# The zero operand of the PSUM-preparing, warm-up and filler matmuls: its dtype and how it is filled at kernel start

A Trainium2 kernel in raw Bass, reviewed for correctness before it was run.

## The reference

~~~python
import numpy as np
import jax
import jax.numpy as jnp
def _softmax(x, axis=-1):
    return jax.nn.softmax(x, axis=axis)
def _gelu(x):
    return jax.nn.gelu(x, approximate=True)
def _silu(x):
    return jax.nn.silu(x)
def _sigmoid(x):
    return jax.nn.sigmoid(x)
def _layernorm(x, axis=-1, eps=1e-05):
    m = jnp.mean(x, axis=axis, keepdims=True)
    v = jnp.var(x, axis=axis, keepdims=True)
    return (x - m) / jnp.sqrt(v + eps)
def _scatter_add(tgt, idx, src, axis=0):
    return tgt.at[idx].add(src)
def _segment_sum(src, seg, n):
    return jax.ops.segment_sum(src, seg, n)
kernel_name = 'mk_cond_resid_d2_seqx_r4_ea204d'
def setup_inputs(seed: int=0):
    np.random.seed(seed)
    _w = jnp.asarray
    def _rec_inputs():
        import jax
        import jax.numpy as jnp
        _rk = jax.random.key(seed)
        x = -0.000125 + 0.9999 * jax.random.normal(jax.random.fold_in(_rk, 1), (16, 256, 512), jnp.float32)
        _lenS = 256 - jax.random.randint(jax.random.fold_in(_rk, 7), (16,), 0, max(1, 256 // 4) + 1, jnp.int32)
        _lenS2 = 256 - jax.random.randint(jax.random.fold_in(_rk, 8), (16,), 0, max(1, 256 // 4) + 1, jnp.int32)
        cond_2048 = 0.000782532 + 0.100527 * jax.random.normal(jax.random.fold_in(_rk, 11), (16, 512), jnp.float32)
        return (x, cond_2048)
    x, cond_2048 = _rec_inputs()
    def _L0_cond_setup():
        import jax, jax.numpy as jnp
        import numpy as np
        key = jax.random.key(seed)
        k1, k2 = jax.random.split(key)
        B, T, C, K = (4, 1024, 512, 4)
        x = jax.random.normal(k1, (B, T, C), dtype=jnp.float32)
        w = jax.random.normal(k2, (K, 1, C), dtype=jnp.float32) * 0.1
        return {'x': x, 'w': w}
    _L0_cond_all = _L0_cond_setup()
    _L0_cond_in = {k: v for k, v in _L0_cond_all.items() if k in ()}
    del _L0_cond_all
    def _L1_cond_setup():
        import jax, jax.numpy as jnp
        import numpy as np
        B, T, D = (16, 128, 512)
        key = jax.random.key(seed)
        k0, k1, k2, k3 = jax.random.split(key, 4)
        scale = 1.0 / np.sqrt(D)
        return {'initial_state': jax.random.normal(k0, (B, D), jnp.float32), 'inputs': jax.random.normal(k1, (B, T, D), jnp.float32), 'W_ih': jax.random.normal(k2, (D, 3 * D), jnp.float32) * scale, 'W_hh': jax.random.normal(k3, (D, 3 * D), jnp.float32) * scale, 'b_ih': jnp.zeros((3 * D,), jnp.float32), 'b_hh': jnp.zeros((3 * D,), jnp.float32)}
    _L1_cond_all = _L1_cond_setup()
    _L1_cond_in = {k: v for k, v in _L1_cond_all.items() if k in ('W_ih', 'W_hh', 'b_ih', 'b_hh')}
    del _L1_cond_all
    return {'x': x, 'cond_2048': cond_2048, 'L1_cond_W_ih': _L1_cond_in['W_ih'], 'L1_cond_W_hh': _L1_cond_in['W_hh'], 'L1_cond_b_ih': _L1_cond_in['b_ih'], 'L1_cond_b_hh': _L1_cond_in['b_hh']}
def reference(x, cond_2048, L1_cond_W_ih, L1_cond_W_hh, L1_cond_b_ih, L1_cond_b_hh):
    import jax
    import jax.numpy as jnp
    def _L0_cond_ref(x, w):
        import jax, jax.numpy as jnp
        import numpy as np
        K = w.shape[0]
        C = x.shape[-1]
        y = jax.lax.conv_general_dilated(x, w, window_strides=(1,), padding=[(K - 1, 0)], dimension_numbers=('NHC', 'HIO', 'NHC'), feature_group_count=C)
        return y
    def _L1_cond_ref(initial_state, inputs, W_ih, W_hh, b_ih, b_hh):
        import jax, jax.numpy as jnp
        import numpy as np
        B, T, D = (16, 128, 512)
        def cell(h, x):
            gi = x @ W_ih + b_ih
            gh = h @ W_hh + b_hh
            i_r, i_z, i_n = jnp.split(gi, 3, axis=-1)
            h_r, h_z, h_n = jnp.split(gh, 3, axis=-1)
            r = jax.nn.sigmoid(i_r + h_r)
            z = jax.nn.sigmoid(i_z + h_z)
            n = jnp.tanh(i_n + r * h_n)
            h_new = (1.0 - z) * n + z * h
            return (h_new, h_new)
        xs = jnp.swapaxes(inputs, 0, 1)
        _, hs = jax.lax.scan(cell, initial_state, xs)
        return jnp.swapaxes(hs, 0, 1)
    x = x + _L0_cond_ref(x, cond_2048[:, None, :])
    x = x + _L1_cond_ref(cond_2048, x, L1_cond_W_ih, L1_cond_W_hh, L1_cond_b_ih, L1_cond_b_hh)
    return x
_drawn_inputs = setup_inputs
def setup_inputs(seed=0):
    import zlib
    import numpy as np
    out = dict(_drawn_inputs(seed))
    spreads = {'L1_cond_b_ih': (0.0, 0.1), 'L1_cond_b_hh': (0.0, 0.1)}
    factors = {}
    for name, (base, spread) in spreads.items():
        noise = np.random.default_rng([zlib.crc32(name.encode()), seed]).standard_normal(out[name].shape)
        drawn = base * np.exp(spread * noise) if base else spread * noise
        out[name] = jnp.asarray(drawn.astype(out[name].dtype))
    for name, factor in factors.items():
        out[name] = (out[name] * factor).astype(out[name].dtype)
    return out
~~~

## The kernel before

This version passed the check below.

~~~python
import concourse.bass as bass
from concourse import mybir
from contextlib import ExitStack
F32 = mybir.dt.float32
BF16 = mybir.dt.bfloat16
ALU = mybir.AluOpType
ACT = mybir.ActivationFunctionType
P = 128
J, C, D = 4, 4, 32
B, T, F = 16, 256, 512
K = 16
CB = C * B
H = 2
CH = C // H
HB = CH * B
G = 2 * CH
TB = 16
NB = T // TB
BANDED = range(1, C)
NQ = P // G
W2 = 2 * TB
LONG = [(a, min(a + W2, T)) for a in range(W2 + TB, T, W2)]
KEEP = 144
LAP = K - 1 + W2
QT = 4
NT = TB // QT
TAPS = 3 * K
FEW = 4
WARM = 6
LATE = 22
IDLE = {0: 5, 1: 3}
M2 = T // 2
RZ, IN, END = CH * D, 3 * CH * D, 4 * CH * D
Q = 3
THIN = 245
STORES = [(n * TB, (n + 1) * TB) for n in range(NB - 1)] + [(T - 16, T - 8), (T - 8, T - 2), (T - 2, T - 1)]
def build(nc, x, cond, w_ih, w_hh, b_ih, b_hh, out):
    assert J * D == P
    ctx = ExitStack()
    with ctx:
        def sb(name, shape, dt=F32):
            return ctx.enter_context(nc.sbuf_tensor(name, shape, dt))
        def pb(name, n=512):
            return ctx.enter_context(nc.psum_tensor(name, [P, n], F32))
        def sem(name):
            return ctx.enter_context(nc.semaphore(name))
        def halves(name):
            return [sem(f"{name}{f}") for f in range(H)]
        x1 = sb("x1", [P, C, KEEP * B])
        xs = sb("xs", [P, C, TB * B])
        xw = {c: sb(f"xw{c}", [P, NQ, 2, B]) for c in BANDED}
        tz = {c: sb(f"tz{c}", [P, NQ, G * K]) for c in BANDED}
        xb = [sb(f"xb{k}", [P, C, LAP * B]) for k in range(2)]
        cpad = sb("cpad", [P, C, TAPS])
        eye = sb("eye", [P, P])
        wih = sb("wih", [P, C, 3 * C, P])
        whh = sb("whh", [P, C, 4 * F])
        cnd = sb("cnd", [P, C, B])
        bih = sb("bih", [P, 3 * C])
        bhh = sb("bhh", [P, 3 * C])
        bcol = sb("bcol", [P, H, 4, CH])
        bc = sb("bc", [P, H, END])
        pre = sb("pre", [P, B])
        zeros = sb("zeros", [P, 512], BF16)
        gt = sb("gt", [P, H, G, D])
        gn = sb("gn", [P, 2, 2, H, CH, B, 2])
        rz = sb("rz", [P, H, 2, HB, 2])
        an = sb("an", [P, H, HB, 2])
        zcp = sb("zcp", [P, H, 2 * CH, B, 2])
        nzh = sb("nzh", [P, H, 2 * CH, B, 2])
        hp = sb("hp", [P, 2, 2 * C + 1, B, 2])
        pg = [[pb(f"pg{q}{f}") for f in range(H)] for q in range(Q)]
        pcv = [pb(f"pcv{q}") for q in range(2)]
        scratch = nc.dram_tensor("taps", (P, C, TAPS), F32)
        s_cnd = sem("s_cnd")
        s_small = sem("s_small")
        s_xs = sem("s_xs")
        s_wih = [sem(f"s_wih{c}") for c in range(C)]
        s_whh = [sem(f"s_whh{c}") for c in range(C)]
        s_whn = sem("s_whn")
        s_xw = {c: sem(f"s_xw{c}") for c in BANDED}
        s_xe = sem("s_xe")
        s_early = sem("s_early")
        s_xb = [[sem(f"s_xb{k}{c}") for c in range(C)] for k in range(len(LONG))]
        s_scr = sem("s_scr")
        s_tz = {c: sem(f"s_tz{c}") for c in BANDED}
        s_out = [sem(f"s_out{k}") for k in range(len(STORES))]
        s_zero = sem("s_zero")
        s_clear = sem("s_clear")
        s_cp = sem("s_cp")
        s_band = sem("s_band")
        s_bits = sem("s_bits")
        s_bcol = sem("s_bcol")
        s_bc = sem("s_bc")
        s_first = sem("s_first")
        s_eye = sem("s_eye")
        s_dg = sem("s_dg")
        s_c3 = sem("s_c3")
        s_ev = sem("s_ev")
        s_long = sem("s_long")
        s_cv = sem("s_cv")
        s_x1 = sem("s_x1")
        s_seed = halves("s_seed")
        s_gi = halves("s_gi")
        s_tin = halves("s_tin")
        s_gh = halves("s_gh")
        s_trz = halves("s_trz")
        s_tn = halves("s_tn")
        s_rz = halves("s_rz")
        s_zc = halves("s_zc")
        s_zh = halves("s_zh")
        s_an = halves("s_an")
        s_n = halves("s_n")
        s_h = halves("s_h")
        s_o = sem("s_o")
        s_last = sem("s_last")
        s_fin = halves("s_fin")
        block = ctx.enter_context(nc.Block())
        def h_of(t, c):
            return hp[:, (t + 1) % 2, 1:, :, 1].rearrange("p (c u) b -> p u c b", u=2)[:, 0, c]
        def diagonal(lag):
            return xb[0][:, :, :].rearrange("p c n -> p (c n)")[:, lag * P:(lag + 1) * P]
        def chunks(a):
            return a.rearrange("p (c b) -> p c b", b=B)
        def x1_of(c, a, b):
            return x1[:, c, a % KEEP * B:(a % KEEP + b - a) * B]
        def window(k):
            return xb[k % 2]
        def products(t):
            def until(t):
                n = C * (t + 1) if t <= THIN else C * (THIN + 1) + (C - 1) * (t - THIN)
                return 2 * H * C + min(n, H * C * (M2 - 2))
            return range(until(t - 1), until(t))
        def inputs(t):
            if t == 0:
                return range(2, 4)
            if t < T - 6:
                return range(t + 3, t + 4)
            return range(t + 2, min(t + 3, T)) if t > T - 6 else range(0)
        def share(total, steps, t):
            a, b = steps
            return range(total * min(max(t - a, 0), b - a) // (b - a), total * min(max(t + 1 - a, 0), b - a) // (b - a))
        ROUNDS = {1: 4, 2: 6, 3: 9}
        TURNED = {1: (5, 7), 2: (7, 9), 3: (10, 12)}
        EARLY = (1, 12)
        SPANS = [(a - W2 - 4, a - 4) for a, _ in LONG]
        BAND = {1: 0, 2: 2, 3: 4}
        WINDOWS = {1: (1, 3), 2: (3, 5), 3: (5, 7)}
        PIECES = 4
        FIRST = [(lag, c) for lag in range(FEW) for c in range(C - 1)]
        REST = [(lag, c) for lag in range(K) for c in range(C - 1)]
        EVERY = [(lag, c) for c in range(C) for lag in range(K)]
        def arriving(k, c):
            at = SPANS[k][0] + W2 // C * c
            return (at - 3, at - 1) if k == c == 0 else (at - 6, at - 2)
        @block.sync
        def _(sp):
            def band(c, g):
                if c == BANDED[0] and g == 0:
                    sp.wait_ge(s_scr, 16)
                    sp.wait_ge(s_band, len(BANDED))
                sp.dma_start(tz[c][W2 * g:W2 * (g + 1), :, g * K:(g + 1) * K],
                             bass.AP(scratch, (g * C + c) * TAPS, [[1, W2], [G * C * TAPS, NQ], [1, K]])
                             ).then_inc(s_tz[c], 16)
            def load(c, q):
                i, g = divmod(q, G)
                sp.dma_start(xw[c][W2 * g:W2 * (g + 1), :, i, :],
                             x[:, c, TB * i * B:(TB * i + W2) * B].rearrange("(p e) (w b) -> e w p b", e=G, b=B)[g]
                             ).then_inc(s_xw[c], 16)
            def load_long(k, c, i):
                a, b = LONG[k]
                if i == c == k == 0:
                    sp.wait_ge(s_c3, 1)
                if i == c == 0 and k == 1:
                    sp.wait_ge(s_early, K)
                if i == 0 and k >= 2:
                    sp.wait_ge(s_long, len(EVERY) * (k - 2) + K * (c + 1))
                n = (K - 1 + b - a) * B
                at, to = n * i // PIECES, n * (i + 1) // PIECES
                first = (a - K + 1) * B
                sp.dma_start(window(k)[:, c, at:to], x[:, c, first + at:first + to]).then_inc(s_xb[k][c], 16)
            def store(k, c):
                a, b = STORES[k]
                sp.wait_ge(s_o, b)
                sp.dma_start(out[:, c, a * B:b * B], x1_of(c, a, b)).then_inc(s_out[k], 16)
            sp.dma_start(cnd[:, :, :], cond).then_inc(s_cnd, 16)
            sp.dma_start(xs[:, :, :], x[:, :, 0:TB * B]).then_inc(s_xs, 16)
            for c in range(C):
                sp.dma_start(wih[:, c, :, :], w_ih[:, c, :, :]).then_inc(s_wih[c], 16)
            for c in range(C):
                sp.dma_start(whh[:, c, F:], w_hh[:, c, :]).then_inc(s_whh[c], 16)
            sp.wait_ge(s_whh[C - 2], 16)
            sp.dma_start(xb[1][:, 0, :], x[:, 0, B:(W2 + TB) * B]).then_inc(s_xe, 16)
            for t in range(T):
                sp.wait_ge(s_h[0], t + 1)
                for c in BANDED:
                    if t == BAND[c]:
                        for g in range(G):
                            band(c, g)
                    for q in share(2 * G, WINDOWS[c], t):
                        load(c, q)
                for k in range(len(LONG)):
                    for c in range(C):
                        for i in share(PIECES, arriving(k, c), t):
                            load_long(k, c, i)
                for k, (a, b) in enumerate(STORES[:NB - 1]):
                    for c in share(C, (b, b + C), t):
                        store(k, c)
                for k, (a, b) in enumerate(STORES[NB - 1:-1], NB - 1):
                    if b == t:
                        sp.wait_ge(s_o, b)
                        sp.dma_start(out[:, :, a * B:b * B], x1_of(slice(None), a, b)).then_inc(s_out[k], 16)
            a, b = STORES[-1]
            sp.wait_ge(s_o, b)
            sp.dma_start(out[:, :, a * B:b * B], x1_of(slice(None), a, b)).then_inc(s_out[len(STORES) - 1], 16)
            sp.wait_ge(s_o, T)
            sp.dma_start(out[:, 0:CH, (T - 1) * B:], x1_of(slice(0, CH), T - 1, T)).then_inc(s_fin[0], 16)
            sp.wait_ge(s_last, 1)
            sp.dma_start(out[:, CH:, (T - 1) * B:], x1_of(slice(CH, C), T - 1, T)).then_inc(s_fin[1], 16)
            for k in range(len(STORES)):
                sp.wait_ge(s_out[k], 16 * (C if k < NB - 1 else 1))
            for f in range(H):
                sp.wait_ge(s_fin[f], 16)
        @block.gpsimd
        def _(pool):
            pool.memset(cpad[:, :, :], 0.0).then_inc(s_cp, 1)
            pool.memset(eye[:, :], 1.0).then_inc(s_eye, 1)
            pool.wait_ge(s_eye, 1)
            pool.affine_select(eye[:, :], eye[:, :], [[-1, P]], ALU.is_equal, 0.0, base=0,
                               channel_multiplier=1).then_inc(s_eye, 1)
            pool.wait_ge(s_cnd, 16)
            pool.wait_ge(s_cp, 1)
            pool.tensor_copy(cpad[:, :, K:2 * K], cnd[:, :, :]).then_inc(s_cp, 1)
            pool.wait_ge(s_cp, 2)
            pool.tensor_scalar(cpad[:, :, 2 * K - 1:2 * K], cpad[:, :, 2 * K - 1:2 * K], 1.0, None,
                               ALU.add).then_inc(s_cp, 1)
            pool.memset(an[:, :, :, :], 0.0).then_inc(s_zero, 1)
            pool.memset(rz[:, :, :, :, :], 0.0).then_inc(s_zero, 1)
            pool.memset(zcp[:, :, :, :, :], 0.0).then_inc(s_zero, 1)
            pool.memset(nzh[:, :, :, :, :], 0.0).then_inc(s_zero, 1)
            pool.wait_ge(s_bc, H)
            for c in BANDED:
                pool.memset(tz[c][:, :, :], 0.0).then_inc(s_band, 1)
            def add_out(t):
                for f in range(H):
                    pool.wait_ge(s_h[f], t + 2)
                o = x1_of(slice(None), t, t + 1)
                pool.tensor_tensor(o, o, h_of(t, slice(None)), ALU.add).then_inc(s_o, 1)
            for t in range(T):
                for f in range(H):
                    pool.wait_ge(s_rz[f], t + 1)
                    pool.wait_ge(s_h[f], t + 1)
                    pool.tensor_tensor(nzh[:, f, ::2, :, 1], chunks(rz[:, f, 1, :, 1]),
                                       h_of(t - 1, slice(f * CH, (f + 1) * CH)),
                                       ALU.mult).then_inc(s_zh[f], 1)
                    if f == 0 and t:
                        add_out(t - 1)
            pool.wait_ge(s_h[0], T + 1)
            o = x1_of(slice(0, CH), T - 1, T)
            pool.tensor_tensor(o, o, h_of(T - 1, slice(0, CH)), ALU.add).then_inc(s_o, 1)
        @block.tensor
        def _(pe):
            def product(q):
                m, f, c = q // (H * C), q // C % H, q % C
                if m < 2 and f == 0:
                    pe.wait_ge(s_wih[c], 16)
                if m < 2 and c < C - 1:
                    pe.wait_ge(s_first, len(FIRST))
                if c == 0:
                    pe.wait_ge(s_seed[f], m + 1)
                    if FEW <= 2 * m < TB:
                        pe.wait_ge(s_first, len(FIRST) + len(REST))
                    elif TB <= 2 * m < LONG[0][0]:
                        pe.wait_ge(s_x1, NT * len(BANDED))
                        pe.wait_ge(s_early, K)
                    elif 2 * m >= LONG[0][0]:
                        pe.wait_ge(s_long, len(EVERY) * sum(a <= 2 * m for a, _ in LONG))
                for j in range(J):
                    i = pe.matmul(pg[m % Q][f][D * j:D * (j + 1), RZ:END], x1_of(c, 2 * m, 2 * m + 2),
                                  wih[:, c, :, :].rearrange("p (g k) (j d) -> p j g k d", g=3, j=J)
                                  [:, j, :, f * CH:(f + 1) * CH],
                                  start=False, stop=True, skip_group_check=True)
                if c == C - 1:
                    i.then_inc(s_gi[f], 1)
            def recur(t, f, c):
                for j in range(J):
                    i = pe.matmul(pg[t // 2 % Q][f][D * j:D * (j + 1), 0:IN],
                                  hp[:, t % 2, 2 * c + 1 - t % 2:2 * c + 3 - t % 2, :, 1].rearrange("p u b -> p (u b)"),
                                  whh[:, c, 0:3 * F].rearrange("p (g j f n) -> p j f g n", g=3, j=J, f=H)[:, j, f],
                                  start=False, stop=True, skip_group_check=True)
                return i
            def recur_first(f, c):
                hh = hp[:, 0, 2 * c + 1:2 * c + 3, :, 1].rearrange("p u b -> p (u b)")
                for j in range(J):
                    o = pg[0][f][D * j:D * (j + 1), :]
                    pe.matmul(o[:, RZ:IN], hh,
                              whh[:, c, F:3 * F].rearrange("p (g j f n) -> p j f g n", g=2, j=J, f=H)[:, j, f],
                              start=False, stop=True, skip_group_check=True)
                    i = pe.matmul(o[:, 0:RZ], hh,
                                  whh[:, c, 3 * F:].rearrange("p (j f n) -> p j f n", j=J, f=H)[:, j, f],
                                  start=False, stop=True, skip_group_check=True)
                return i
            def turn(c, r):
                k = c - BANDED[0]
                if r == 0:
                    pe.wait_ge(s_xw[c], 128)
                    pe.wait_ge(s_tz[c], 64)
                    if k >= 2:
                        pe.wait_ge(s_x1, NT * (k - 1))
                for j in range(J):
                    i = pe.matmul(pcv[k % 2][D * j:D * (j + 1), r * G * K:(r + 1) * G * K],
                                  xw[c][:, j * NQ // J + r, :, :].rearrange("p i b -> p (i b)"),
                                  tz[c][:, j * NQ // J + r, :], start=True, stop=True)
                if r == NQ // J - 1:
                    i.then_inc(s_cv, 1)
            def tap(lag, w, begin=False):
                return pe.matmul(pcv[0][:, lag * B:TB * B], w, xs[:, C - 1, 0:(TB - lag) * B],
                                 start=begin, stop=lag == K - 1, skip_group_check=True)
            pe.wait_ge(s_clear, 1)
            for q in range(Q):
                for f in range(H):
                    pe.matmul(pg[q][f][:, :], zeros[:, 0:P], zeros[:, :], start=True, stop=True).then_inc(s_bits, 1)
            for _ in range(WARM):
                pe.matmul(pcv[0][:, :], zeros[:, 0:P], zeros[:, :], start=True, stop=True)
            pe.wait_ge(s_xs, 16)
            pe.wait_ge(s_eye, 2)
            tap(0, eye[:, :], True)
            for lag in range(K):
                pe.wait_ge(s_dg, lag + 1)
                i = tap(lag, diagonal(lag))
            i.then_inc(s_c3, 1)
            for c in range(C):
                if c == C - 1:
                    pe.wait_ge(s_ev, 1)
                for m in range(2):
                    for f in range(H):
                        product((m * H + f) * C + c)
            pe.wait_ge(s_tin[0], 1)
            pe.wait_ge(s_tin[1], 1)
            for f in range(H):
                pe.wait_ge(s_h[f], 1)
            for c in range(C):
                pe.wait_ge(s_whh[c], 16)
                if c < C - 1:
                    pe.wait_ge(s_whn, c + 1)
                for f in range(H):
                    if c < C - 1:
                        recur(0, f, c)
                    else:
                        recur_first(f, c).then_inc(s_gh[f], 1)
                for _ in range(IDLE.get(c, 0)):
                    pe.matmul(pcv[0][:, :], zeros[:, 0:P], zeros[:, :], start=True, stop=True)
            pe.wait_ge(s_whn, C)
            for q in products(0):
                product(q)
            for t in range(1, T):
                m = t // 2
                pe.wait_ge(s_h[0], t + 1)
                recur(t, 0, 0)
                recur(t, 0, 1)
                if t % 2 == 0:
                    pe.wait_ge(s_tin[1], m + 1)
                recur(t, 1, 0)
                pe.wait_ge(s_h[1], t + 1)
                recur(t, 0, 2)
                recur(t, 0, 3).then_inc(s_gh[0], 1)
                recur(t, 1, 1)
                recur(t, 1, 2)
                recur(t, 1, 3).then_inc(s_gh[1], 1)
                if t % 2:
                    pe.wait_ge(s_tin[0], min(m + 2, M2))
                for c in range(C):
                    for q in products(t)[c:c + 1]:
                        product(q)
                    for e, at in ROUNDS.items():
                        for r in range(2 * c, 2 * c + 2):
                            if t == at:
                                turn(e, r)
        @block.scalar
        def _(act):
            def seed(m, f):
                if m < Q:
                    act.wait_ge(s_bits, 2 * Q)
                    act.wait_ge(s_bc, H)
                else:
                    act.wait_ge(s_tn[f], 2 * (m - Q) + 2)
                act.activation(pg[m % Q][f][:, 0:END], bc[:, f, :], ACT.Copy).then_inc(s_seed[f], 1)
            act.dma_start(bih[:, :], b_ih).then_inc(s_small, 16)
            act.dma_start(bhh[:, :], b_hh).then_inc(s_small, 16)
            act.wait_ge(s_cp, 3)
            act.dma_start(scratch[:, :, :], cpad[:, :, :]).then_inc(s_scr, 16)
            act.wait_ge(s_eye, 2)
            act.wait_ge(s_cnd, 16)
            for lag in range(K):
                act.activation(diagonal(lag), eye[:, :], ACT.Copy, scale=cnd[:, C - 1, K - 1 - lag:K - lag]).then_inc(s_dg, 1)
            for m in range(Q):
                for f in range(H):
                    seed(m, f)
            act.wait_ge(s_c3, 1)
            act.activation(x1[:, C - 1, 0:TB * B], pcv[0][:, 0:TB * B], ACT.Copy).then_inc(s_ev, 1)
            act.activation(pre[:, :], cnd[:, 0, :], ACT.Sigmoid)
            for c in range(C):
                act.wait_ge(s_whh[c], 16)
                act.activation(whh[:, c, 0:F], whh[:, c, 3 * F:], ACT.Copy).then_inc(s_whn, 1)
            act.wait_ge(s_zero, 4)
            for t in range(T):
                u = slice(t % 2 * B, (t % 2 + 1) * B)
                for f in range(H):
                    act.wait_ge(s_trz[f], t + 1)
                    act.activation(rz[:, f, :, :, 1].rearrange("p g (c b) -> p (g c) b", b=B), gt[:, f, :, u],
                                   ACT.Sigmoid).then_inc(s_rz[f], 1)
                    act.activation(zcp[:, f, ::2, :, 1], gt[:, f, CH:, u],
                                   ACT.Sigmoid, scale=-1.0).then_inc(s_zc[f], 1)
                    act.wait_ge(s_an[f], t + 1)
                    act.activation(nzh[:, f, ::2, :, 0], chunks(an[:, f, :, 1]), ACT.Tanh).then_inc(s_n[f], 1)
                if t % 2 and t // 2 + Q < M2:
                    for f in range(H):
                        seed(t // 2 + Q, f)
        @block.vector
        def _(dve):
            def first(q):
                lag, c = FIRST[q]
                if lag:
                    dve.wait_ge(s_first, q - (C - 1) + 1)
                a, b = lag, FEW
                o = x1[:, c, a * B:b * B]
                dve.scalar_tensor_tensor(o, xs[:, c, (a - lag) * B:(b - lag) * B], cnd[:, c, K - 1 - lag:K - lag],
                                         o if lag else xs[:, c, a * B:b * B], ALU.mult, ALU.add).then_inc(s_first, 1)
            def rest(q):
                lag, c = REST[q]
                if lag:
                    dve.wait_ge(s_first, len(FIRST) + q - (C - 1) + 1)
                a, b = max(FEW, lag), TB
                o = x1[:, c, a * B:b * B]
                dve.scalar_tensor_tensor(o, xs[:, c, (a - lag) * B:(b - lag) * B], cnd[:, c, K - 1 - lag:K - lag],
                                         o if lag else xs[:, c, a * B:b * B], ALU.mult, ALU.add).then_inc(s_first, 1)
            def long(k, q):
                lag, c = EVERY[q]
                a, b = LONG[k]
                if lag == 0:
                    dve.wait_ge(s_xb[k][c], 16 * PIECES)
                if q == 0 and b > KEEP:
                    for n in range(max(a - KEEP, 0) // TB, (b - 1 - KEEP) // TB + 1):
                        dve.wait_ge(s_out[n], 16 * C)
                if lag:
                    dve.wait_ge(s_long, len(EVERY) * k + q)
                o, xx, n = x1_of(c, a, b), window(k), b - a
                now = xx[:, c, (K - 1) * B:(K - 1 + n) * B]
                dve.scalar_tensor_tensor(o, xx[:, c, (K - 1 - lag) * B:(K - 1 - lag + n) * B],
                                         cnd[:, c, K - 1 - lag:K - lag],
                                         o if lag else now, ALU.mult, ALU.add).then_inc(s_long, 1)
            def early(lag):
                if lag:
                    dve.wait_ge(s_early, lag)
                else:
                    dve.wait_ge(s_xe, 16)
                o, xx, n = x1_of(0, TB, TB + W2), xb[1], W2 * B
                dve.scalar_tensor_tensor(o, xx[:, 0, (K - 1 - lag) * B:(K - 1 - lag) * B + n],
                                         cnd[:, 0, K - 1 - lag:K - lag],
                                         o if lag else xx[:, 0, (K - 1) * B:(K - 1) * B + n],
                                         ALU.mult, ALU.add).then_inc(s_early, 1)
            def spread(c, q):
                k = c - BANDED[0]
                if q == 0:
                    dve.wait_ge(s_cv, k + 1)
                lo, hi = K - 1 - q * QT, K - 1 - q * QT - QT
                cols = pcv[k % 2][:, :].rearrange("p (d s) -> p s d", s=K)[:, lo:(hi if hi >= 0 else None):-1, :]
                o = x1[:, c, TB * B:(TB + W2) * B].rearrange("p (i t b) -> p t i b", i=2, b=B)[:, q * QT:(q + 1) * QT]
                dve.transpose(o, cols).then_inc(s_x1, 1)
            def transpose_in(m, f):
                dve.wait_ge(s_gi[f], m + 1)
                dve.transpose(gn[:, m % 2, :, f, :, :, 1].rearrange("p u c b -> p c u b"),
                              pg[m % Q][f][:, IN:END]).then_inc(s_tin[f], 1)
            def transpose_rz(t, f):
                dve.wait_ge(s_gh[f], t + 1)
                dve.transpose(gt[:, f, :, :].rearrange("p c r -> p (c r)"),
                              pg[t // 2 % Q][f][:, RZ:IN]).then_inc(s_trz[f], 1)
            def transpose_n(t, f):
                dve.transpose(gn[:, t // 2 % 2, :, f, :, :, 0].rearrange("p u c b -> p c u b"),
                              pg[t // 2 % Q][f][:, 0:RZ]).then_inc(s_tn[f], 1)
            def scan_n(t, f):
                dve.wait_ge(s_rz[f], t + 1)
                dve.wait_ge(s_tn[f], t + 1)
                dve.wait_ge(s_tin[f], t // 2 + 1)
                dve.tensor_tensor_scan(an[:, f].rearrange("p n s -> p (n s)"),
                                       rz[:, f, 0].rearrange("p n s -> p (n s)"),
                                       gn[:, t // 2 % 2, t % 2, f].rearrange("p c b s -> p (c b s)"),
                                       0.0, ALU.mult, ALU.add).then_inc(s_an[f], 1)
            def scan_h(t, f):
                dve.wait_ge(s_n[f], t + 1)
                dve.wait_ge(s_zh[f], t + 1)
                dve.wait_ge(s_zc[f], t + 1)
                if t > 1:
                    dve.wait_ge(s_o, t - 1)
                a, n = 2 * f * CH + 1, 2 * CH - 1
                dve.tensor_tensor_scan(hp[:, (t + 1) % 2, a:a + n].rearrange("p c b s -> p (c b s)"),
                                       zcp[:, f, 0:n].rearrange("p c b s -> p (c b s)"),
                                       nzh[:, f, 0:n].rearrange("p c b s -> p (c b s)"),
                                       0.0, ALU.mult, ALU.add).then_inc(s_h[f], 1)
            dve.memset(zeros[:, :], 0.0).then_inc(s_clear, 1)
            dve.memset(hp[:, :, :, :, :], 0.0).then_inc(s_clear, 1)
            dve.wait_ge(s_cnd, 16)
            dve.wait_ge(s_clear, 2)
            for f in range(H):
                dve.tensor_copy(h_of(-1, slice(f * CH, (f + 1) * CH)),
                                cnd[:, f * CH:(f + 1) * CH, :]).then_inc(s_h[f], 1)
            dve.wait_ge(s_small, 32)
            dve.tensor_copy(bcol[:, :, 3, :], bih[:, 2 * C:].rearrange("p (f k) -> p f k", f=H)).then_inc(s_bcol, 1)
            dve.tensor_copy(bcol[:, :, 0, :], bhh[:, 2 * C:].rearrange("p (f k) -> p f k", f=H)).then_inc(s_bcol, 1)
            for g in range(2):
                dve.tensor_tensor(bcol[:, :, 1 + g, :], bih[:, g * C:(g + 1) * C].rearrange("p (f k) -> p f k", f=H),
                                  bhh[:, g * C:(g + 1) * C].rearrange("p (f k) -> p f k", f=H),
                                  ALU.add).then_inc(s_bcol, 1)
            dve.wait_ge(s_bcol, 4)
            for f in range(H):
                dve.transpose(bc[:, f, :].rearrange("p (k d) -> p k d", d=D),
                              bcol[:, f].rearrange("p s k -> p (s k)").unsqueeze(2).to_broadcast([P, 4 * CH, D])
                              ).then_inc(s_bc, 1)
            dve.wait_ge(s_xs, 16)
            for q in range(len(FIRST)):
                first(q)
            for q in range(len(REST) - LATE):
                rest(q)
            dve.wait_ge(s_zero, 4)
            transpose_in(0, 0)
            transpose_in(0, 1)
            for q in range(len(REST) - LATE, len(REST)):
                rest(q)
            for t in range(T):
                transpose_rz(t, 0)
                transpose_n(t, 0)
                scan_n(t, 0)
                transpose_rz(t, 1)
                transpose_n(t, 1)
                scan_h(t, 0)
                scan_n(t, 1)
                for i in inputs(t):
                    transpose_in(i // H, i % H)
                scan_h(t, 1)
                for c, steps in TURNED.items():
                    for q in share(NT, steps, t):
                        spread(c, q)
                for lag in share(K, EARLY, t):
                    early(lag)
                for k, steps in enumerate(SPANS):
                    for q in share(len(EVERY), steps, t):
                        long(k, q)
            dve.wait_ge(s_h[1], T + 1)
            o = x1_of(slice(CH, C), T - 1, T)
            dve.tensor_tensor(o, o, h_of(T - 1, slice(CH, C)), ALU.add).then_inc(s_last, 1)
    return nc
def kernel(x, cond_2048, L1_cond_W_ih, L1_cond_W_hh, L1_cond_b_ih, L1_cond_b_hh):
    import numpy as np
    import concourse.bacc as bacc
    from concourse.bass_utils import run_bass_kernel_spmd
    def rows(a):
        return np.ascontiguousarray(np.asarray(a).reshape(J, C, D, -1).transpose(0, 2, 1, 3).reshape(P, C, -1))
    def bias(b):
        return np.ascontiguousarray(np.asarray(b).reshape(3, J, C, D).transpose(1, 3, 0, 2).reshape(P, 3 * C))
    w_ih = rows(L1_cond_W_ih).reshape(P, C, 3, J, C, D).transpose(0, 1, 2, 4, 3, 5).reshape(P, C, 3 * C, P)
    arrays = {
        "x": rows(np.asarray(x).transpose(2, 1, 0).reshape(F, T * B)),
        "cond": rows(np.asarray(cond_2048).T),
        "w_ih": np.ascontiguousarray(w_ih),
        "w_hh": rows(L1_cond_W_hh),
        "b_ih": bias(L1_cond_b_ih),
        "b_hh": bias(L1_cond_b_hh),
    }
    nc = bacc.Bacc("TRN2", target_bir_lowering=False, num_devices=1)
    args = [nc.dram_tensor(n, a.shape, F32, kind="ExternalInput").ap() for n, a in arrays.items()]
    out = nc.dram_tensor("out", (P, C, T * B), F32, kind="ExternalOutput").ap()
    build(nc, *args, out)
    r = run_bass_kernel_spmd(nc, [arrays], core_ids=[0])
    got = r.results[0]["out"].reshape(J, D, C, T, B).transpose(4, 3, 0, 2, 1)
    return np.ascontiguousarray(got.reshape(B, T, F))
~~~

## The change

The kernel keeps a `zeros` tile that TensorE multiplies by itself to set the written-bits of the six `pg` banks, to warm the array and to fill idle gaps early in the recurrence. The change holds that tile in float32r instead of bfloat16. VectorE now fills it with a `tensor_scalar` that multiplies a broadcast column of `cnd` by 0.0, so the tile comes from an arithmetic instruction that writes float32r. The semaphore counts and the rest of the pipeline stay as they were.

~~~diff
--- before.py
+++ after.py
@@ -60,9 +60,9 @@
         bhh = sb("bhh", [P, 3 * C])
         bcol = sb("bcol", [P, H, 4, CH])
         bc = sb("bc", [P, H, END])
         pre = sb("pre", [P, B])
-        zeros = sb("zeros", [P, 512], BF16)
+        zeros = sb("zeros", [P, 512], mybir.dt.float32r)
         gt = sb("gt", [P, H, G, D])
         gn = sb("gn", [P, 2, 2, H, CH, B, 2])
         rz = sb("rz", [P, H, 2, HB, 2])
         an = sb("an", [P, H, HB, 2])
@@ -496,9 +496,9 @@
                 dve.tensor_tensor_scan(hp[:, (t + 1) % 2, a:a + n].rearrange("p c b s -> p (c b s)"),
                                        zcp[:, f, 0:n].rearrange("p c b s -> p (c b s)"),
                                        nzh[:, f, 0:n].rearrange("p c b s -> p (c b s)"),
                                        0.0, ALU.mult, ALU.add).then_inc(s_h[f], 1)
-            dve.memset(zeros[:, :], 0.0).then_inc(s_clear, 1)
+            dve.tensor_scalar(zeros[:, :], cnd[:, 0, 0:1].to_broadcast([P, 512]), 0.0, None, ALU.mult).then_inc(s_clear, 1)
             dve.memset(hp[:, :, :, :, :], 0.0).then_inc(s_clear, 1)
             dve.wait_ge(s_cnd, 16)
             dve.wait_ge(s_clear, 2)
             for f in range(H):
~~~

## The check

The check is the build for the chip, then a run in the instruction-level simulator with its race detector on. The run must end, and the outputs must be finite and agree with the reference within bounds. The ways it can end:

A. it passes
B. a data race: two accesses to the same memory (SBUF, PSUM or DRAM) that nothing orders, a PSUM bank conflict among them
C. a semaphore race: a wait that different increments can meet, or an increment or clear that is not ordered with a wait and can change what the wait sees
D. deadlock or hang: instructions wait on each other for ever, whether the build finds the cycle, the simulator stops, or the run times out
E. NaN or inf turns up in an output or on the way
F. wrong values: finite, but they differ from the reference by more than the check allows
G. a read of memory that was never written or still holds another tile's data, or an access out of bounds
H. the build refuses the kernel: no space, an operand or instruction that the hardware rules do not allow, or a check of the builder such as low-precision accumulation
I. the chip stops the program with an error

## The review, before the run

**`cnd` at the head of the VectorE stream (highest risk).**
- The new first VectorE instruction is `dve.tensor_scalar(zeros[:, :], cnd[:, 0, 0:1].to_broadcast([P, 512]), 0.0, None, ALU.mult)`. It reads 128 partitions of `cnd`.
- The only writer of `cnd` is `sp.dma_start(cnd[:, :, :], cond).then_inc(s_cnd, 16)`, the first instruction on the sync queue.
- VectorE's wait, `dve.wait_ge(s_cnd, 16)`, comes two instructions later, after this read and after the memset of `hp`. Nothing precedes the read on VectorE: no wait, no barrier, no other semaphore.
- The old instruction was a memset with no input, so its place ahead of the wait was harmless. The new one has an input, and its place now matters.
- The other early readers of `cnd` are protected. GpSimd waits `s_cnd` before `tensor_copy(cpad...)`, ScalarE waits it before the diagonals, and VectorE's own `tensor_copy(h_of(-1...))` follows the wait.

**What the read sees.**
- The Trainium skill's page on DMA gives about 2 µs of fixed cost per transfer and says data has landed only at the full count of 16. VectorE has nothing to wait for, so it reads while the write is pending or in flight.
- This is an unordered read and write of the same SBUF bytes, for the race detector to report.
- Were the race not reported, the bytes would still be the simulator's NaN fill, and NaN times 0.0 is NaN. `zeros` would be NaN, and `pe.matmul(pg[q][f][:, :], zeros[:, 0:P], zeros[:, :], ...)` would put NaN in all six `pg` banks.
- The seeds from `act.activation(pg[m % Q][f][:, 0:END], bc[:, f, :], ACT.Copy)` would overwrite columns 0–255, the ones the recurrence uses. A NaN could therefore stay off the output, but it would exist on the way.

**`zeros` to TensorE.** The fill increments `s_clear` to 1 and the `hp` memset takes it to 2. TensorE waits for 1 and VectorE waits for 2. Both increments come from one engine in order, as before. Every later use of `zeros` is a read, so nothing overwrites it.

**Build rules.**
- Both operands of each affected matmul are slices of `zeros`, so both are float32r.
- The output is 512 fp32 columns, exactly one 2 KiB bank.
- The sole producer of `zeros` writes float32r from fp32 input.
- The broadcast is a stride-0 read of a [P, 1] slice, and the file already uses `to_broadcast` for `bcol`. A dtype refusal is possible but not indicated.

**Space.** `zeros` grows from 1 KiB to 2 KiB per partition. The SBUF tensors then total about 174,000 bytes, against roughly 208 KiB usable. PSUM is unchanged at eight banks, six `pg` and two `pcv`.

**Written bits.** The `start=True` matmuls still cover all 128 partitions and 512 columns of each `pg` bank. Later `start=False` products therefore still accumulate onto the bias seeds, which wait for `s_bits` to reach `2 * Q` = 6.

**`pcv[0]`.**
- The warm-up matmuls run before `tap(0, eye, True)` on the same queue.
- The `IDLE` matmuls come after `pe.wait_ge(s_ev, 1)`, so ScalarE has already evacuated the bank.
- The convolution in `turn` restarts its own groups. None of this depends on the dtype of `zeros`.

**Deadlock and semaphores.** No wait or increment was added or removed. The fill waits for nothing, so no cycle can form.

**Numerics.** With the wait in place, a finite `cnd` times 0.0 gives plus or minus zero, and a zero product is right in either format.

**Least trusted place.** The `tensor_scalar` that reads `cnd` ahead of `dve.wait_ge(s_cnd, 16)`. Moving that wait above it would close the hole. As written, no line orders the DMA's write before VectorE's read. The remaining doubt is whether the report names the unordered pair, the NaN or the unwritten read.

Chances: A 2%, B 72%, C 1%, D 1%, E 11%, F 1%, G 7%, H 4%, I 1%.

Forecast: B

## The result

The version read memory that it had not written, or went out of bounds.

~~~text
RuntimeError: Attempt to read data for sbuf tensor cnd (id: 20) accessed memory that's uninitialized
~~~

## The repair

A later version passed the same check. Against the failing version:

~~~diff
--- before.py
+++ after.py
@@ -316,7 +316,7 @@
             def tap(lag, w, begin=False):
                 return pe.matmul(pcv[0][:, lag * B:TB * B], w, xs[:, C - 1, 0:(TB - lag) * B],
                                  start=begin, stop=lag == K - 1, skip_group_check=True)
-            pe.wait_ge(s_clear, 1)
+            pe.wait_ge(s_clear, 3)
             for q in range(Q):
                 for f in range(H):
                     pe.matmul(pg[q][f][:, :], zeros[:, 0:P], zeros[:, :], start=True, stop=True).then_inc(s_bits, 1)
@@ -497,10 +497,13 @@
                                        zcp[:, f, 0:n].rearrange("p c b s -> p (c b s)"),
                                        nzh[:, f, 0:n].rearrange("p c b s -> p (c b s)"),
                                        0.0, ALU.mult, ALU.add).then_inc(s_h[f], 1)
-            dve.tensor_scalar(zeros[:, :], cnd[:, 0, 0:1].to_broadcast([P, 512]), 0.0, None, ALU.mult).then_inc(s_clear, 1)
             dve.memset(hp[:, :, :, :, :], 0.0).then_inc(s_clear, 1)
+            dve.wait_ge(s_clear, 1)
+            dve.tensor_copy(zeros[:, 0:256], hp[:, :, 1:, :, :].rearrange("p a b c d -> p a (b c d)")[:,0, 0:256]).then_inc(s_clear, 1)
+            dve.wait_ge(s_clear, 2)
+            dve.tensor_copy(zeros[:, 256:512], hp[:, :, 1:, :, :].rearrange("p a b c d -> p a (b c d)")[:,0, 0:256]).then_inc(s_clear, 1)
             dve.wait_ge(s_cnd, 16)
-            dve.wait_ge(s_clear, 2)
+            dve.wait_ge(s_clear, 3)
             for f in range(H):
                 dve.tensor_copy(h_of(-1, slice(f * CH, (f + 1) * CH)),
                                 cnd[:, f * CH:(f + 1) * CH, :]).then_inc(s_h[f], 1)
~~~

## Which parts matter

Each of these was run through the same check:

- only the part of the repair at lines 319 to 319 (from `pe.wait_ge(s_clear, 1)`) of the failing version: read memory that it had not written, or went out of bounds, as before
- only the part of the repair at lines 500 to 503 (from `dve.tensor_scalar(zeros[:, :], cnd[:, 0, 0:1].to_broadcast([P, 512]), `) of the failing version: failed with a data race ("RaceCondition: Single-core race (core 0) / READ(zeros) without proper synchronization with prior op WRITE(zeros) which is DVE instruction #2, but this READ is only synchronized with DVE instructions through #1. / Prior Instruction I-19877 : DVE TensorCopy wait:S[s_clear]>=1 out=[dt.float32r@zeros_set:[[512, 128], [1, 256]]] in=[dt.float32@hp_set+32:[[576, 128], [1, 256]]]  update:S[s_clear]++1")

## Why

**The fault.** The VectorE stream opens with `dve.tensor_scalar(zeros[:, :], cnd[:, 0, 0:1].to_broadcast([P, 512]), 0.0, None, ALU.mult).then_inc(s_clear, 1)`. The only writer of `cnd` is `sp.dma_start(cnd[:, :, :], cond).then_inc(s_cnd, 16)`, and VectorE's `dve.wait_ge(s_cnd, 16)` stands two instructions after the read. The replaced `dve.memset(zeros[:, :], 0.0)` had no input, so in its case the wait could safely come later.

**How the message comes about.** Both queues start together. The fill waits for nothing. The read ran before `cnd` had been written, and the simulator stopped with "Attempt to read data for sbuf tensor cnd (id: 20) accessed memory that's uninitialized". The missing order between DMA and read is also a race in principle, but no run shows the detector reporting that pair.

**What the repair does.** The `tensor_scalar` is deleted, so VectorE reads nothing of `cnd` before `dve.wait_ge(s_cnd, 16)`. Two `tensor_copy` instructions now fill `zeros`, 256 columns each, from `hp[:, 0, 1:]`, after `dve.wait_ge(s_clear, 1)` has confirmed the memset of `hp`. The source spans 8 × 16 × 2 = 256 elements of zero. This cures the fault: the input is on chip, written and waited for.

**Why TensorE's count changes.** Before, the first increment of `s_clear` came from the fill of `zeros`. Now the `hp` memset gives 1 and the copies give 2 and 3. TensorE's `pe.wait_ge(s_clear, 1)` would pass before any of `zeros` existed, so it becomes 3.

**What the partial runs decide.**
- The TensorE line alone leaves the early read of `cnd`, and the same failure returns. That version also has only two increments of `s_clear` against a wait for 3, but the run ended before this could show.
- The VectorE lines alone remove the uninitialised read and then race: "READ(zeros) without proper synchronization with prior op WRITE(zeros) which is DVE instruction #2, but this READ is only synchronized with DVE instructions through #1". Counting the stream, #1 is the `hp` memset and #2 is the first copy.

So the VectorE lines remove the reported fault, and the TensorE line follows from the new order of increments. Both are needed in this form.

**Lines inside the VectorE part.** `dve.wait_ge(s_clear, 3)` also matters by the code: the copies into `h_of(-1, ...)` write `cnd` into `hp[:, 0, 1::2, :, 1]`, which lies in what the two fills of `zeros` read. `dve.wait_ge(s_clear, 2)` separates two copies that write disjoint halves and read the same bytes, so no data dependence asks for it. Neither line was run apart.

**What is not the cause.** The change of `zeros` to `mybir.dt.float32r` stays in the passing version.

**Not settled.** Moving `dve.wait_ge(s_cnd, 16)` above the `tensor_scalar` would leave every `s_clear` count alone and should also cure the fault (not run). It would hold TensorE's first matmuls until `cnd` arrives.

## On a chip

The ordering fault is real on a chip: the Trainium skill's page "DMA: Bandwidth & Descriptors" says data has landed only at the full count of 16, so VectorE would multiply stale or partly loaded bytes by 0.0, giving zero if they are finite and NaN otherwise. By the code the output would probably survive, because the bias seeds overwrite columns 0 to 255 of the `pg` banks and the later `start=True` matmuls overwrite what is read from `pcv[0]`. No chip run is shown.

## The review in hindsight

The review found the exact line, the missing wait and the only writer, then chose B at 72% and gave G 7%. The step that went wrong is "This is an unordered read and write of the same SBUF bytes, for the race detector to report." It held it far likelier that the detector would speak before the check on unwritten memory, though it named the unwritten read among the remaining doubts.

Its own facts left the other way open. The DMA is "The only writer of `cnd`", and VectorE "has nothing to wait for". The read could therefore run before the first write, and the message shows that the read met unwritten bytes. The review got as far as "the bytes would still be the simulator's NaN fill" but followed that to NaN in PSUM, when the read itself is what gets refused.

Its finding that a dtype refusal was "not indicated" held: the run reached a data read, and the float32r tile is kept in the passing version.

## What to carry to other kernels

When a constant fill is replaced by an instruction with an input, place it again in its queue: check that the wait for that input stands above it. If the input comes from a DMA and the reader is at the head of its queue, the read can run before the first write, and an unwritten read can be reported in place of a race. When the producer of a buffer moves behind other increments of the same semaphore, recount every wait on it, as the race with `pe.wait_ge(s_clear, 1)` left unchanged shows.
